# A change to a kernel

A Trainium2 kernel in raw Bass. Each change is traced through the code before it is run; then its result is given, and at the end why.

## The inputs

From the reference program:

~~~python
kernel_name = 'mk_gnn_resnorm_d4_gnn_r8_8fa63c'
~~~

The reference program's inputs, by name, type and shape:

~~~text
x: float32 [6250, 128]
src: int32 [106250]
dst: int32 [106250]
edge_attr_128: float32 [106250, 128]
edge_attr_16: float32 [106250, 16]
edge_attr_64: float32 [106250, 64]
L0_gnn_eps: float32 [4]
L0_gnn_W1: float32 [4, 128, 128]
L0_gnn_b1: float32 [4, 128]
L0_gnn_bn1_g: float32 [4, 128]
L0_gnn_bn1_b: float32 [4, 128]
L0_gnn_W2: float32 [4, 128, 128]
L0_gnn_b2: float32 [4, 128]
L0_gnn_bn2_g: float32 [4, 128]
L0_gnn_bn2_b: float32 [4, 128]
L0_gnn_obn_g: float32 [4, 128]
L0_gnn_obn_b: float32 [4, 128]
L0_gnn_ln_g: float32 [128]
L0_gnn_ln_b: float32 [128]
L0_gnn_fp_W1: float32 [128, 256]
L0_gnn_fp_b1: float32 [256]
L0_gnn_fp_ln1_g: float32 [256]
L0_gnn_fp_ln1_b: float32 [256]
L0_gnn_fp_W2: float32 [256, 128]
L0_gnn_fp_b2: float32 [128]
L0_gnn_fp_ln2_g: float32 [128]
L0_gnn_fp_ln2_b: float32 [128]
L1_gnn_W_S_w: float32 [128, 128]
L1_gnn_W_S_b: float32 [128]
L1_gnn_W_T_w: float32 [128, 128]
L1_gnn_W_T_b: float32 [128]
L1_gnn_T_w: float32 [128, 64]
L1_gnn_T_b: float32 [128]
L2_gnn_We: float32 [16, 128]
L2_gnn_be: float32 [128]
L2_gnn_W1: float32 [4, 128, 128]
L2_gnn_b1: float32 [4, 128]
L2_gnn_W2: float32 [4, 128, 128]
L2_gnn_b2: float32 [4, 128]
L2_gnn_gamma: float32 [4, 128]
L2_gnn_beta: float32 [4, 128]
L3_gnn_WQ: float32 [128, 128]
L3_gnn_WK: float32 [128, 128]
L3_gnn_WV: float32 [128, 128]
L3_gnn_WE: float32 [128, 128]
L3_gnn_bn_gamma: float32 [128]
L3_gnn_bn_beta: float32 [128]
~~~

## The kernel

This version passes the check below. Parts that the changes do not touch are left out, as marked.

~~~python
from contextlib import ExitStack
import numpy as np
import concourse.bass as bass
from concourse import mybir
F32, I32, U8, U16 = mybir.dt.float32, mybir.dt.int32, mybir.dt.uint8, mybir.dt.uint16
BF16 = mybir.dt.bfloat16
ALU, ACT = mybir.AluOpType, mybir.ActivationFunctionType
PE_E, DVE_E, SP_E = mybir.EngineType.PE, mybir.EngineType.DVE, mybir.EngineType.SP
ds = bass.ds
N, E, D = 6250, 106250, 128
P = 128
LAYERS = 4
# ... lines 13 to 20 left out
RING = 4
# ... lines 22 to 24 left out
NT = 125
NTILES = N // NT
BKT = NTILES + 1
NODES_PAD = BKT * P
UNIT = 4
GSLOTS = P * UNIT
GROUPS = ((E + (UNIT - 1) * NTILES * NTILES) // UNIT + NTILES * (P - 1)) // P + 1
Q = 8
COPIES = 16
TRIPS = -(-GROUPS // (2 * Q)) * 2
GROUPS = TRIPS * Q
UNITS = GROUPS * P
SLOTS = UNITS * UNIT
SURE = E // GSLOTS
GCOLS = -(-GROUPS // P)
HB = 8
PIECES = 8
PGROUPS = GROUPS // PIECES
# ... lines 43 to 48 stand in the diff
SWEEPS = NBLK // SLOTS_PS
AX = A64 + 2
REC = 328
AT_EH, AT_EA, AT_A64, AT_META = 0, D, 2 * D, 2 * D + AX
MSG_W = UNIT * D
ATT_W = UNIT * (D + AX)
XT, HT, AC, NA, RE = range(5)
def weight_columns():
    at, where = 0, {}
    for name, width in (("w1", LAYERS * D), ("w2", LAYERS * D), ("v1", LAYERS * D), ("v2", LAYERS * D),
                        ("f1", 2 * D), ("f2", 2 * D), ("ws", D), ("wt", D), ("we", D), ("kv", 2 * D), ("q", D)):
        where[name] = at
        at += width
    return where, at
def row_columns():
    at, where = 0, {}
    for name, width in (("ln_g", D), ("ln_b", D), ("f_b1", 2 * D), ("f_g1", 2 * D), ("f_h1", 2 * D),
                        ("f_b2", D), ("f_g2", D), ("f_h2", D), ("v_b2", LAYERS * D), ("gamma", LAYERS * D),
                        ("beta", LAYERS * D), ("eps", LAYERS)):
        where[name] = at
        at += width
    return where, at
# ... lines 71 to 75 left out
R_AT, R_N = row_columns()
C_AT, C_N = feature_columns()
def network(do):
# ... lines 79 to 82 left out
    for l in range(LAYERS):
        act = ACT.Identity if l == LAYERS - 1 else ACT.Relu
        do("edges", "sum", l)
        do("linear", [(("w1", l), AC)], ACT.Identity, f"b1{l}", HT, f"bn1_g{l}", f"bn1_b{l}")
        do("norm_linear", HT, AC, ("w2", l), f"b2{l}", f"bn2_g{l}", f"bn2_b{l}")
        do("norm_apply", HT, AC, act, (f"obn_g{l}", f"obn_b{l}"))
        do("norm_out", AC, HT, act, None)
    do("layer_norm", NA, D, ("ln_g", 0), ("ln_b", 0), False, AC, None, False)
# ... lines 91 to 94 left out
    do("linear_nat", [(AC, "f2", 0), (RE, "f2", D)], D, "f_b2", NA, None)
    do("load_x", HT)
    do("layer_norm", NA, D, ("f_g2", 0), ("f_h2", 0), True, None, None, False)
    do("add", NA, HT)
    do("layer_norm", NA, D, None, None, False, XT, None, False)
    do("edges", "attr", 0)
    do("linear", [(("ws", 0), XT), (("wt", 0), AC), ("attr", HT)], ACT.Relu, "s_b", AC, None, None)
    do("to_nat", AC, RE)
    do("add", RE, NA)
    do("layer_norm", RE, D, None, None, False, XT, None, False)
    do("copy", NA, RE)
    for l in range(LAYERS):
        do("edges", "msg", l)
        do("conv", l)
        do("layer_norm", NA, D, ("gamma", l), ("beta", l), False, XT if l < LAYERS - 1 else None, None, True)
    do("add", NA, RE)
    do("layer_norm", NA, D, None, None, False, XT, None, False)
# ... lines 112 to 116 left out
    do("norm_out", AC, HT, ACT.Identity, None)
    do("layer_norm", NA, D, None, None, False, None, "out", False)
# ... lines 119 to 128 left out
class Chain:
    def __init__(self, eng, sem):
        self.eng, self.sem, self.n, self.base, self.k = eng, sem, 0, None, 0
    def mark(self, ins):
        ins.then_inc(self.sem, 1)
# ... lines 134 to 137 left out
    def wait(self):
        self.eng.wait_ge(self.sem, self.n if self.base is None else self.base + self.k)
    def link(self, ins):
        self.mark(ins)
        self.wait()
    def trip(self, i, per):
        self.base, self.k = self.n + i * per, 0
    def leave(self, trips, per):
        assert self.k == per, (self.k, per)
        self.n, self.base = self.n + trips * per, None
def program(nc, A):
    ctx = ExitStack()
    with ctx:
        def sb(name, shape, dt=F32):
            return ctx.enter_context(nc.sbuf_tensor(name, shape, dt))
        def sem(name):
            return ctx.enter_context(nc.semaphore(name))
        def sems(name, n=RING):
            return [sem(f"{name}{k}") for k in range(n)]
        rec = nc.dram_tensor("rec", [SLOTS + GSLOTS, REC], F32).ap()
        pair_s = nc.dram_tensor("pair_s", [2 * UNITS, 2], I32).ap()
        node_row = {w: nc.dram_tensor(f"node_row_{w}", [UNITS], I32) for w in "ds"}
        msg_units = nc.dram_tensor("msg_units", [UNITS + P, MSG_W], F32).ap()
        att_units = nc.dram_tensor("att_units", [UNITS + P, ATT_W], F32).ap()
        tile_row = nc.dram_tensor("tile_row", [4, GCOLS, P], I32).ap()
# ... lines 163 to 169 left out
        big = sb("big", [P, 5 * NODES_PAD])
# ... lines 171 to 174 left out
        node = {w: sb(f"node_{w}", [P, GROUPS * UNIT], U8) for w in "ds"}
        unit_at = {w: sb(f"unit_at_{w}", [P, GROUPS], I32) for w in "ds"}
        src_at = sb("src_at", [P, GROUPS * UNIT], I32)
        tile_at = sb("tile_at", [1, 4, GROUPS], I32)
        last_at = sb("last_at", [1, BKT], I32)
        gath = sb("gath", [P, Q, MSG_W])
        onehot = sb("onehot", [P, RING, GSLOTS])
        row_b = sb("row_b", [P, 2 * Q // RING, RING * GSLOTS], U8)
        idx_ring = sb("idx_ring", [P, RING, PER], I32)
# ... lines 184 to 195 left out
        ps = ctx.enter_context(nc.psum_tensor("ps", [P, 8, 512], F32))
        def T(b, n=N, rows_=P):
            return big[0:rows_, b * NODES_PAD:b * NODES_PAD + n]
        def nat(b, w=D):
            return big[0:NT, b * NODES_PAD:b * NODES_PAD + NTILES * w].rearrange("p (t w) -> p t w", w=w)
        def weight(name, off=0, width=D):
            return weights[:, W_AT[name] + off:W_AT[name] + off + width]
        def row(name, width=D):
            name, l = name if isinstance(name, tuple) else (name, 0)
            at = R_AT[name] + l * D
            return rows[0:NT, at:at + width]
        def feat(name):
            return feats[:, C_AT[name]:C_AT[name] + 1]
        at = [0]
        def part_of_big(shape, start=None):
            if start is not None:
                at[0] = start
            n = int(np.prod(shape[1:]))
            v = big[0:shape[0], at[0]:at[0] + n]
            at[0] += n
            assert at[0] <= 5 * NODES_PAD
            if len(shape) == 5:
                v = v.rearrange("p (a b c d) -> p a b c d", a=shape[1], b=shape[2], c=shape[3])
            elif len(shape) == 4:
                v = v.rearrange("p (a b c) -> p a b c", a=shape[1], b=shape[2])
            elif len(shape) == 3:
                v = v.rearrange("p (a b) -> p a b", a=shape[1])
            return v
        meta_e = part_of_big([P, COLS, 3], HT * NODES_PAD).bitcast(I32)
        tiles_of_e = part_of_big([P, 2, COLS])
        tile_f = {w: tiles_of_e[:, k, :] for k, w in enumerate("ds")}
        oh_e = part_of_big([P, RING * PER * BKT]).bitcast(BF16)\
            .rearrange("p (r t k b) -> p r t k b", r=RING, t=2, k=PER)
        prod = part_of_big([P, PER, 2, BKT])
        look = part_of_big([P, PER, 2])
        rank_e = part_of_big([P, PER])
        unit_i = part_of_big([P, PER]).bitcast(I32)
        same = part_of_big([P, PER, PER * P])
        earlier = part_of_big([P, PER * P])
        lower = earlier[:, (PER - 1) * P:]
        before = part_of_big([P, P])
        ones = part_of_big([P, P])
        tab = part_of_big([BKT, 2, 2 * BKT])
        turned_e = part_of_big([BKT, 2, PER * P])
        tile_b = part_of_big([BKT, RING, PER * P // 4]).bitcast(U8)
        key_b = part_of_big([P, RING, PER * P // 2]).bitcast(U16)
        a16_w = part_of_big([A16_4, PER, D])
        assert at[0] <= NA * NODES_PAD
        blank = part_of_big([P, UNIT, REC], RE * NODES_PAD)
        attr_t = part_of_big([P, RING, PER * P])
        a16_t = gath[0:A16_4, 0:RING, 0:P]
        key_i = {w: part_of_big([P, COLS]).bitcast(I32) for w in "ds"}
        key_f = part_of_big([P, COLS])
        assert at[0] <= 5 * NODES_PAD
        rec_r = part_of_big([P, RING, PER, REC], XT * NODES_PAD)
        bucket = part_of_big([P, COLS])
        assert at[0] <= HT * NODES_PAD
        small = gath[:, 4:8, :].rearrange("p a b -> p (a b)")
        sm_at = [0]
        def of_small(shape):
# ... lines 256 to 258 left out
            assert sm_at[0] <= 4 * MSG_W
# ... lines 260 to 270 left out
        last_f = of_small([1, BKT])
        trash_at = of_small([P, 1])
        blank_at = sb("blank_at", [BKT, BKT], I32)
        tiles_i = sb("tiles_i", [P, 4, GCOLS], I32)
        oh_h = onehot[:, :, :].rearrange("p a b -> p (a b)")[:, 0:2 * 2 * HB * BKT]\
            .rearrange("p (r t k b) -> p r t k b", r=2, t=2, k=HB)
        keys_t = gath[:, 0, 0:P].bitcast(U16).rearrange("p (b e) -> p b e", b=2)
        dst_tiles_t = gath[:, 0, P:P + P // 2].bitcast(U8).rearrange("p (b e) -> p b e", b=2)
        src_v = gath[:, 1:3, :].rearrange("p a b -> p (a b)")[:, 0:COLS].bitcast(I32)
        meta_in = part_of_big([P, GROUPS, UNIT, 4], HT * NODES_PAD).bitcast(I32)
        pair = part_of_big([P, GROUPS, 2], AC * NODES_PAD).bitcast(I32)
        group_at = part_of_big([P, GROUPS]).bitcast(I32)
        pair_to = part_of_big([P, GROUPS]).bitcast(I32)
        pair_blank = row_b[:, 0:2, :].rearrange("p a b -> p (a b)")[:, 0:GROUPS * 8].bitcast(I32)\
            .rearrange("p (g w) -> p g w", w=2)
# ... lines 286 to 291 stand in the diff
        oht_r = weights[:, GROUPS * UNIT:GROUPS * UNIT + 2 * GSLOTS].rearrange("p (r k e) -> p r k e", r=2, k=PER)
        assert GROUPS * UNIT + 2 * GSLOTS <= W_AT["ws"]
        sc_r = gath[:, 4:8, :].rearrange("p r (h d) -> p r h d", d=DH)
        hots = onehot[:, :, 0:UNIT * NT].rearrange("p r (k e) -> p r k e", e=NT)
        ea_kept = sem("ea_kept")
        stage_done = sem("stage_done")
        keys_in, vals_in, loaded = sem("keys_in"), sem("vals_in"), sem("loaded")
        consts, pool_step = sem("consts"), sem("pool_step")
        dve_chain, score_chain = sem("dve_chain"), sem("score_chain")
        blank_made, zeroed, tail_blank = sem("blank_made"), sem("zeroed"), sem("tail_blank")
        keys_made, keys_turned, keys_kept, keys_out = sem("keys_made"), sem("keys_turned"), sem("keys_kept"), sems("keys_out", 2)
        hist_hot, hist_read = sem("hist_hot"), sem("hist_read")
        table_step, table_sums = sem("table_step"), sem("table_sums")
        rows_made, rows_moved = sem("rows_made"), sem("rows_moved")
        last_blank, unit_blank = sem("last_blank"), sem("unit_blank")
        pair_hot, turned, ranked = (sem(k) for k in ("pair_hot", "turned", "ranked"))
        run_ready, tab_kept, look_ready, looked = (sem(k) for k in ("run_ready", "tab_kept", "look_ready", "looked"))
        placed, rec_mm, rec_ready = sem("placed"), sem("rec_mm"), sem("rec_ready")
        att_in, att2_in, key_in, rec_out = sems("att_in"), sems("att2_in"), sems("key_in"), sems("rec_out")
        tile_in = sems("tile_in")
        meta_loaded = sems("meta_loaded", PIECES)
        pair_made, pair_out, rows_out, src_in = sem("pair_made"), sem("pair_out"), sem("rows_out"), sem("src_in")
        pair_in, words_made = sem("pair_in"), sem("words_made")
        stored, gathered, ea_in = (sems(k, Q) for k in ("stored", "gathered", "ea_in"))
# ... lines 316 to 321 stand in the diff
        attn_ready, score_ready, exp_done = sem("attn_ready"), sem("score_ready"), sem("exp_done")
        q_hot, q_rows = sem("q_hot"), sem("q_rows")
        kv_in, eh_in = sems("kv_in"), sems("eh_in")
        attn_hot, attn_sums = sem("attn_hot"), sem("attn_sums")
        q_row_in = sems("q_row_in", Q)
        hidden_full, hidden_free = sem("hidden_full"), sem("hidden_free")
        added = sem("added")
        ln_fifth = sem("ln_fifth")
        mm_full, mm_free = sem("mm_full"), sem("mm_free")
        act_blk = sem("act_blk")
        var_ready, std_ready = sem("var_ready"), sem("std_ready")
        stat_ready = sem("stat_ready")
        ln_part = sem("ln_part")
# ... lines 335 to 340 stand in the diff
            def do(kind, *args):
                names = [kind, (kind, args[0])] if kind == "edges" else [kind]
                if kind in ("linear", "to_nat", "to_t", "linear_nat", "norm_linear", "norm_out", "conv") \
                        or (kind == "layer_norm" and args[5] is not None):
                    names.append("blocks")
                if kind == "layer_norm" and args[2] is not None:
                    names.append("scaled")
                if kind in ("norm_linear", "norm_out", "norm_apply"):
                    names.append("applied")
                if kind == "load_x" or kind == "linear_nat" and args[4]:
                    names.append("io")
                if kind == "norm_out" and args[3] or kind == "layer_norm" and args[6]:
                    names.append("io_fifths")
                if kind in ("layer_norm", "attend", "norm_linear", "norm_apply") \
                        or (kind == "linear" and args[4] is not None):
# ... lines 356 to 369 left out
        def tiles_of(engine, which, g, count_):
            return nc.values_load_multi_w_load_instructions(
                tile_at[0:1, which, ds(g, count_)], engines=[engine], min_val=0, max_val=NODES_PAD - P,
                skip_runtime_bounds_check_because="they are tile numbers times a width")[1]
        SUM_D, SUM_S, NAT_D, NAT_S = range(4)
# ... lines 375 to 381 left out
        def _(sp):
            def setup(n):
# ... lines 384 to 386 left out
                for dst, src in ((weights[:, :], A["weights"]), (feats[:, :], A["feats"]),
                                 (rows[:, :], A["rows"].partition_broadcast(P)),
                                 (attr_w[:, :], A["attr_w"]),
                                 (nat(NA), A["x"].rearrange("(t p) w -> p t w", p=NT))):
# ... lines 391 to 411 left out
            def scatter(n):
# ... lines 413 to 417 left out
                def trip(i, first):
                    for q in range(RING):
# ... lines 420 to 424 left out
                        sp.dma_start(tile_b[:, q, :], dst_tile_row[cols].partition_broadcast(BKT)).then_inc(tile_in[q], 16)
                        sp.dma_start(key_b[:, q, :], key_row[cols].partition_broadcast(P)).then_inc(key_in[q], 16)
# ... lines 427 to 437 left out
            def metadata(n):
                for k in range(PIECES):
                    g = slice(k * PGROUPS, (k + 1) * PGROUPS)
                    for j in range(UNIT):
                        sp.dma_start(meta_in[:, g, j, :], rec_gpj[:, g, j, AT_META:AT_META + 4].bitcast(I32))\
                          .then_inc(meta_loaded[k], 16)
                sp.dma_start(T(XT), A["x_t"]).then_inc(src_in, 16)
                with nc.allow_non_contiguous_dma(reason="one word of each unit"):
                    sp.wait_ge(pair_made, PIECES)
                    sp.dma_start(node_row["d"].ap().rearrange("(g p) -> p g", p=P),
                                 node["d"][:, :].bitcast(I32)).then_inc(rows_out, 16)
# ... lines 449 to 455 left out
            def edges(n, way, l):
                w = own[way][0]
                base, laps_before = n["edges"] * GROUPS, n["edges"] * TRIPS
# ... lines 459 to 466 left out
                laps(sp, TRIPS // 2, lap)
                if n["edges"] == 0:
                    units_by = pair_s[0:UNITS, :].rearrange("(g p) w -> p g w", p=P)
                    with nc.allow_non_contiguous_dma(reason="one word of each unit"):
                        sp.dma_start(node["s"][:, :].bitcast(I32), units_by[:, :, 0]).then_inc(src_in, 16)
# ... lines 472 to 484 left out
                if way == "msg":
                    before_it = n["edges", way]
# ... lines 487 to 492 left out
                    rolled(sp, TRIPS, load_ea)
            def attn(n):
                def load_row(i, q):
                    sp.dma_start(row_b[:, q // RING, q % RING * GSLOTS:(q % RING + 1) * GSLOTS],
                                 node_bytes["d"][ds((i * Q + q) * GSLOTS, GSLOTS)].partition_broadcast(P))\
                      .then_inc(q_row_in[q], 16)
                def lap(i, first, last):
                    for q in range(Q):
# ... lines 501 to 507 left out
                        sp.dma_start(eh_r[:, q % RING, :, :], rec[ds(g * GSLOTS, GSLOTS), AT_EH:AT_EH + D]
# ... lines 509 to 511 left out
                laps(sp, TRIPS, lap)
            total = walk(sp, setup=setup, scatter=scatter, metadata=metadata, edges=edges, attn=attn)
            sp.wait_ge(stage_done, total)
        @block.gpsimd
        def _(pool):
# ... lines 517 to 562 left out
            def edges(n, way, l):
                w = own[way][2]
                base, laps_before = n["edges"] * GROUPS, n["edges"] * TRIPS
# ... lines 566 to 570 left out
                for q in range(Q):
                    pool.wait_ge(stored[q], 16 * (laps_before + TRIPS))
# ... lines 573 to 589 left out
            walk(pool, setup=setup, scatter=scatter, metadata=metadata, edges=edges, attn=attn)
        @block.tensor
        def _(pe):
# ... lines 593 to 644 left out
                            pe.matmul(ps[:, 4 + r, c], attr_t[:, q, c], weight("we"), start=True, stop=True)
                        pe.matmul(ps[:, 6 + r, :], a16_t[:, q, :], a16_w.rearrange("p k d -> p (k d)"), start=True, stop=True)\
                          .then_inc(rec_mm, 1)
                pe.wait_ge(loaded, 16 * (5 + PER))
                laps(pe, LOADS, lap)
            def edges(n, way, l):
                _, nat_row, _, _ = own[way]
                base, laps_before = n["edges"] * GROUPS, n["edges"] * TRIPS
                ring = unit_ring(way)
                def rows_of(i, first, last):
                    at_ = tiles_of(PE_E, nat_row, i * Q, Q)
                    for q in range(Q):
                        g, r = i * Q + q, q % RING
                        pe.wait_ge(row_hot, base + g + 1)
                        if not (first and q < RING):
# ... lines 660 to 668 stand in the diff
                        g, r = i * Q + q, q % RING
                        pe.wait_ge(onehot_ready, base + g + 1)
                        if way == "msg":
                            pe.wait_ge(msg_ready, n["edges", way] * GROUPS + g + 1)
                        else:
                            pe.wait_ge(gathered[q], 16 * (laps_before + i + 1))
                        if not (first and q < RING):
                            pe.wait_ge(seg_added, base + g - RING + 1)
                        for j in range(UNIT):
                            ins = pe.matmul(ps[:, RING + r, 0:NT], ring[:, q, j, 0:D], hots[:, r, j, :],
                                            start=j == 0, stop=j == UNIT - 1)
                        if way == "attr":
                            for j in range(UNIT):
                                ins = pe.matmul(ps[0:AX, RING + r, P:P + NT], a64_r[:, q, j, :], hots[:, r, j, :],
                                                start=j == 0, stop=j == UNIT - 1)
                        ins.then_inc(seg_done, 1)
                laps(pe, TRIPS, sums)
            def attn(n):
                def q_of(g, q, at_):
                    pe.wait_ge(q_hot, g + 1)
                    for k in range(PER):
                        last = pe.matmul(ps[:, 6 + q % 2, k * P:(k + 1) * P], oht_r[0:NT, q % 2, k, :],
                                         big[0:NT, ds(at_ + RE * NODES_PAD, P)], start=True, stop=True)
# ... lines 692 to 702 left out
                for q, at_ in enumerate(tiles_of(PE_E, NAT_D, 0, 2)):
                    q_of(q, q, at_)
                def lap(i, first, last):
                    at_ = tiles_of(PE_E, NAT_D, i * Q + 2, Q if not last else Q - 2)
                    for q in range(Q):
                        if not (last and q >= Q - 2):
                            q_of(i * Q + q + 2, (q + 2) % RING, at_[q])
                        if not (first and q == 0):
                            sums(i * Q + q - 1, (q - 1) % RING)
                laps(pe, TRIPS, lap)
# ... lines 713 to 743 left out
            def to_t(n, src, w, off, dst):
                def one(j, s):
                    for k in range(2):
                        at_ = src * NODES_PAD + off + (2 * j + k) * w
                        last = pe.transpose(ps[:, s, k * NT:(k + 1) * NT],
                                            big[0:NT, at_:at_ + D],
# ... lines 750 to 772 left out
            def layer_norm(n, b, w, g, h, relu, to, tab, have):
# ... lines 774 to 781 left out
                def one(j, s):
                    for k in range(2):
                        at_ = b * NODES_PAD + (2 * j + k) * w
                        last = pe.transpose(ps[:, s, k * NT:(k + 1) * NT], big[0:NT, at_:at_ + D], ident[0:NT, 0:NT])
                    return last
                blocks(n, one, fixed=True, ready=ready)
            def conv(n, l):
# ... lines 789 to 793 left out
                def one(j, s):
# ... lines 795 to 797 left out
                    for k in range(2):
                        last = pe.matmul(ps[0:NT, s, k * D:(k + 1) * D],
                                         T(HT)[:, j * BLK + k * NT:j * BLK + (k + 1) * NT], weight("v2", l * D),
# ... lines 801 to 804 left out
            walk(pe, buckets=buckets, scatter=scatter, edges=edges, attn=attn, linear=linear, to_nat=to_nat, to_t=to_t,
                 linear_nat=linear_nat, norm_linear=norm_linear, norm_out=norm_out, layer_norm=layer_norm, conv=conv)
        @block.scalar
        def _(act):
            def buckets(n):
                for b in range(-(-COLS // P)):
# ... lines 811 to 814 left out
                    act.activation(keys_t[0:w, b % 2, :], ps[0:w, 1 + b % 2, 0:P], ACT.Copy)
                    act.activation(dst_tiles_t[0:w, b % 2, :], ps[0:w, 1 + b % 2, P:2 * P], ACT.Copy).then_inc(keys_kept, 1)
# ... lines 817 to 822 left out
            def scatter(n):
                def keep_table(g, q, first):
# ... lines 825 to 827 left out
                    act.activation(tab[:, q % 2, 0:BKT], ps[0:BKT, 2, 0:BKT], ACT.Copy).then_inc(tab_kept, 1)
# ... lines 829 to 834 left out
                def evict(g, q):
                    act.wait_ge(rec_mm, g + 1)
                    r = q % 2
                    act.activation(rec_r[:, q, :, AT_EH:AT_EH + D], ps[:, 4 + r, :].rearrange("p (k f) -> p k f", f=D),
                                   ACT.Copy)
                    act.activation(rec_r[:, q, :, AT_EA:AT_EA + D], ps[:, 6 + r, :].rearrange("p (k f) -> p k f", f=D),
                                   ACT.Silu)
                    act.copy(rec_r[:, q, :, AT_META:AT_META + 3].bitcast(I32), meta_e[:, ds(g * PER, PER), :])\
# ... lines 843 to 847 left out
                            keep_table(g + 1, (q + 1) % RING, head == 0 and q == 0)
                        load_a64(g, q, None if head == 0 else i)
                        if q:
                            evict(g - 1, q - 1)
                        elif head != 0:
                            evict(g - 1, RING - 1)
                keep_table(0, 0, True)
                trip(0, 0, False)
                trip(1, 1, False)
                with act.Fori(2, LOADS - 1) as i:
                    trip(i, 2, False)
                trip(LOADS - 1, 2, True)
                evict(RING * LOADS - 1, RING - 1)
            def edges(n, way, l):
                w = own[way][0]
# ... lines 863 to 871 stand in the diff
                            act.wait_ge(rows_mm, base + i * (2 * Q) + h * Q + q + 1)
                            if not (first and h == 0):
                                act.wait_ge(stored[q], 16 * (laps_before + i * 2 + h))
                            act.activation(ring[:, q, :, 0:D], ps[:, q % RING, :].rearrange("p (k f) -> p k f", f=D),
                                           ACT.Copy).then_inc(evicted, 1)
                            if q % RING == 0 and not last:
                                act.wait_ge(row_hot, base + i * (2 * Q) + h * Q + q + RING)
                                load_rows(i + 1, (h * Q + q) // RING)
# ... lines 880 to 885 stand in the diff
                    for k in range(2 * Q // RING):
                        load_rows(0, k, own[PASSES[n["edges"] + 1]][0])
                if way == "msg":
                    with act.Fori(0, TRIPS) as i:
                        for q in range(Q):
                            act.wait_ge(msg_sum, n["edges", way] * GROUPS + Q * i + q + 1)
                            act.activation(gath[:, q, :], gath[:, q, :], ACT.Relu).then_inc(msg_ready, 1)
            def attn(n):
                def one_hots(g, q, wait):
                    if wait:
                        act.wait_ge(attn_sums, g - RING + 1)
                    for k in range(PER):
                        last = act.activation(hots[:, q, k, :], iota[:, 0:NT], ACT.Abs, scale=-1.0,
                                              bias=node_f[:, ds(g * PER + k, 1)])
                    last.then_inc(distances, 1)
# ... lines 901 to 935 left out
            def to_nat(n, src, dst):
                evacuate(n, lambda j, s: act.activation(
                    big[0:NT, ds(dst * NODES_PAD + j * 2 * D, 2 * D)], ps[0:NT, s, 0:2 * D], ACT.Copy), True)
            def to_t(n, src, w, off, dst):
                evacuate(n, lambda j, s: act.activation(T(dst)[:, ds(j * BLK, BLK)], ps[:, s, 0:BLK], ACT.Copy), True)
# ... lines 941 to 953 left out
            def store_fifth(tab, b, i):
                for p in MOST, REST:
                    act.dma_start(table[tab][ds(i * (FIFTH * NT), FIFTH * NT), :].rearrange("(t p) w -> p t w", p=NT)[p],
                                  big[p, ds(b * NODES_PAD + i * (FIFTH * D), FIFTH * D)]
# ... lines 958 to 962 left out
            def norm_out(n, src, dst, func, tab):
                base = n["blocks"] * NBLK
                def out(i):
                    for s in range(SLOTS_PS):
                        act.wait_ge(mm_full, base + SLOTS_PS * i + s + 1)
                        act.activation(big[0:NT, ds(NA * NODES_PAD + s * 2 * D + i * (SLOTS_PS * 2 * D), 2 * D)],
                                       ps[0:NT, s, 0:2 * D], ACT.Copy).then_inc(mm_free, 1)
                    if tab is not None:
                        act.wait_ge(mm_free, base + SLOTS_PS * i + SLOTS_PS)
                        store_fifth(tab, NA, i)
# ... lines 973 to 981 left out
            def layer_norm(n, b, w, g, h, relu, to, tab, have):
# ... lines 983 to 985 left out
                def out(i):
# ... lines 987 to 992 left out
                    if to is not None:
                        for s in range(SLOTS_PS):
                            act.wait_ge(mm_full, base + SLOTS_PS * i + s + 1)
                            act.activation(T(to)[:, ds(s * BLK + i * (SLOTS_PS * BLK), BLK)], ps[:, s, 0:BLK],
                                           ACT.Copy).then_inc(mm_free, 1)
                def fifth(i, first):
                    for k in range(FIFTH):
                        t = big[0:NT, ds(b * NODES_PAD + k * w + i * (FIFTH * w), w)]
# ... lines 1001 to 1011 left out
            def conv(n, l):
                for j in range(NBLK):
                    act.wait_ge(hidden_full, n["conv"] * NBLK + j + 1)
                    act.activation(T(HT)[:, j * BLK:(j + 1) * BLK], hid(j), ACT.Silu,
                                   bias=feat(f"v_b1{l}")).then_inc(hidden_free, 1)
            def linear_nat(n, terms, w, bias, dst, tab):
                if tab is None:
                    if bias == "f_b2":
                        for p in MOST, REST:
                            act.dma_start(nat(HT)[p], A["x"].rearrange("(t p) w -> p t w", p=NT)[p]).then_inc(io_done, 16)
# ... lines 1022 to 1028 left out
                act.nop(nofuse=True).then_inc(stage_done, 1)
            def load_x(n, b):
                act.wait_ge(io_done, 2 * 16 * (n["io"] + 1))
                act.nop(nofuse=True).then_inc(stage_done, 1)
            walk(act, buckets=buckets, scatter=scatter, edges=edges, attn=attn, linear=linear, to_nat=to_nat, to_t=to_t,
                 norm_apply=norm_apply, norm_linear=norm_linear, norm_out=norm_out, layer_norm=layer_norm,
                 attend=attend, conv=conv, linear_nat=linear_nat, load_x=load_x)
        @block.vector
        def _(dve):
            ch, sch = Chain(dve, dve_chain), Chain(dve, score_chain)
            def setup(n):
                dve.wait_ge(consts, 6)
                ch.mark(dve.memset(blank, 0.0))
                ch.link(dve.memset(a16_w, 0.0))
                dve.memset(one[:, :], 1.0)
                dve.memset(rec_r[:, :, :, AT_A64 + A64:AT_META], 1.0)
                dve.memset(rec_r[:, :, :, AT_META + 4:REC], 0.0)
                dve.memset(big[0:NT, NA * NODES_PAD + NTILES * D:(NA + 1) * NODES_PAD], 0.0)
                dve.memset(pair_blank[:, :, 0], -1)
                dve.memset(pair_blank[:, :, 1], UNITS)
                ch.link(dve.tensor_scalar(trash_at, part[:, :], float(UNITS), None, ALU.add))
                dve.memset(blank[:, :, AT_META + 1:AT_META + 3].bitcast(I32), 255)
                dve.tensor_copy(blank[:, :, AT_META + 3].bitcast(I32), trash_at.to_broadcast([P, UNIT])).then_inc(blank_made, 1)
                dve.nop(nofuse=True).then_inc(stage_done, 1)
            def buckets(n):
                dve.wait_ge(keys_in, 32)
                for w in "ds":
                    t = tile_f[w]
                    ch.link(dve.tensor_copy(key_f, key_i[w]))
                    ch.link(dve.tensor_scalar(t, key_f, 1.0 / NT, -0.5 * (NT - 1) / NT, ALU.mult, ALU.add))
                    ch.link(dve.tensor_scalar(t, t, MAGIC, None, ALU.add))
                    ch.link(dve.tensor_scalar(t, t, -MAGIC, None, ALU.add))
                    ch.link(dve.scalar_tensor_tensor(meta_e[:, :, 2 if w == "d" else 1], t, -float(NT), key_f,
                                                     ALU.mult, ALU.add))
                dve.scalar_tensor_tensor(bucket, tile_f["d"], 64.0, tile_f["s"], ALU.mult, ALU.add).then_inc(keys_made, 1)
                def trip(i, first):
                    for r in range(2):
                        if not first:
                            dve.wait_ge(hist_read, 2 * i + r - 1)
                        for k, w in enumerate("ds"):
                            last = dve.tensor_tensor(
# ... lines 1070 to 1083 left out
                ch.mark(dve.tensor_tensor(pre[:, :, :], hist_in[:, :, :], hist_u[:, :, :], ALU.subtract))
# ... lines 1085 to 1110 left out
                ch.link(dve.tensor_scalar(blank_f[:, :], blank_f[:, :], tr, None, ALU.subtract))
# ... lines 1112 to 1114 left out
                for k in range(2):
                    last = dve.tensor_tensor(tab[:, k, BKT:2 * BKT], ps[0:BKT, 6, 0:BKT], base_u[:, 0, :], ALU.subtract)
# ... lines 1117 to 1119 left out
            def scatter(n):
# ... lines 1121 to 1135 left out
                def lap(i, first, last_lap):
                    ch.trip(i, 4 * RING)
                    for q in range(RING):
# ... lines 1139 to 1148 left out
                        for k in range(PER):
                            last = dve.scalar_tensor_tensor(same[:, k, 0:(k + 1) * P], key_b[:, q, 0:(k + 1) * P],
# ... lines 1151 to 1165 left out
                        ch.mark(dve.tensor_tensor(rec_r[:, q, :, AT_META + 3].bitcast(I32), unit_i[:, :], look[:, :, 1], ALU.add))
# ... lines 1167 to 1176 left out
                    ch.link(dve.tensor_copy(unit_at["d"][:, g], meta_in[:, g, 0, 3]))
                    if k == 0:
                        dve.wait_ge(pool_step, 5)
                    ch.link(dve.scalar_tensor_tensor(pair_to[:, g], unit_at["d"][:, g], float(UNITS), group_at[:, g],
                                                     ALU.is_ge, ALU.mult))
                    ch.mark(dve.tensor_tensor(pair_to[:, g], pair_to[:, g], unit_at["d"][:, g], ALU.add))
                    dve.tensor_copy(pair_b[:, g, 0:UNIT], meta_in[:, g, :, 1])
                    dve.tensor_copy(node["d"][:, s].rearrange("p (g j) -> p g j", j=UNIT), meta_in[:, g, :, 2])
                    dve.tensor_copy(src_at[:, s].rearrange("p (g j) -> p g j", j=UNIT), meta_in[:, g, :, 0])\
                       .then_inc(pair_made, 1)
                dve.wait_ge(pair_in, 16)
                dve.tensor_copy(group_at.bitcast(U8).rearrange("p (g w) -> p g w", w=UNIT), pair_b[:, :, 0:UNIT])\
                   .then_inc(words_made, 1)
            def edges(n, way, l):
# ... lines 1191 to 1209 stand in the diff
                    dve.tensor_copy(T(AC), T(XT))
                else:
                    dve.memset(T(AC), 0.0)
                    dve.memset(T(HT, NODES_PAD, AX), 0.0)
                ch.link(dve.memset(T(AC, NODES_PAD)[:, N:], 0.0))
                def one_hots(g, r, fresh):
                    if not fresh:
                        dve.wait_ge(seg_done, base + g - RING + 1)
                    dve.tensor_tensor(hots[:, r, :, :], iota[:, 0:NT].unsqueeze(1).to_broadcast([P, UNIT, NT]),
                                      node[w][:, ds(g * UNIT, UNIT)].unsqueeze(2).to_broadcast([P, UNIT, NT]),
                                      ALU.is_equal).then_inc(onehot_ready, 1)
                def message(i, q):
                    dve.wait_ge(gathered[q], 16 * (laps_before + i + 1))
                    dve.wait_ge(ea_in[q], 16 * (n["edges", way] * TRIPS + i + 1))
                    dve.tensor_tensor(gath[:, q, :], gath[:, q, :], ea_r[:, q, :], ALU.add).then_inc(msg_sum, 1)
                def add(g, r, at_, first):
                    dve.wait_ge(seg_done, base + g + 1)
                    if not first:
                        dve.wait_ge(seg_added, base + g)
                    a = big[:, ds(at_ + AC * NODES_PAD, NT)]
                    ins = dve.tensor_tensor(a, a, ps[:, RING + r, 0:NT], ALU.add)
                    if way == "attr":
# ... lines 1232 to 1238 stand in the diff
                one_hots(1, 1, True)
                if way == "msg":
                    dve.tensor_tensor(nat(NA), nat(NA), row(("v_b2", l)).unsqueeze(1).to_broadcast([NT, NTILES, D]),
                                      ALU.add)
                    message(0, 0)
                    message(0, 1)
                def lap(i, first, last):
                    at_ = tiles_of(DVE_E, sum_row, i * Q, Q)
                    for q in range(Q):
                        g = i * Q + q
                        if not (last and q >= Q - 2):
                            one_hots(g + 2, (q + 2) % RING, first and q < 2)
                        if way == "msg" and not (last and q >= Q - 2):
                            message(i + (q + 2) // Q, (q + 2) % Q)
                        add(g, q % RING, at_[q], first and q == 0)
                laps(dve, TRIPS, lap)
                dve.wait_ge(seg_added, base + GROUPS)
                dve.nop(nofuse=True).then_inc(stage_done, 1)
            def attn_prep(n):
                dve.memset(big[0:NT, RE * NODES_PAD + NTILES * D:(RE + 1) * NODES_PAD], 0.0)
                dve.tensor_copy(node_f, node["d"][:, :]).then_inc(stage_done, 1)
            def attn(n):
                lag = 3
                dve.memset(T(AC, NODES_PAD), 0.0)
                ch.link(dve.memset(T(HT, NODES_PAD), 0.0))
                two = big[:, :].rearrange("p (b n) -> p b n", b=5)
                def q_one_hots(i, q):
                    dve.wait_ge(q_row_in[q], 16 * (i + 1))
                    dve.tensor_scalar(oht_r[0:NT, q % 2, :, :],
                                      row_b[0:NT, q // RING, q % RING * GSLOTS:(q % RING + 1) * GSLOTS]
# ... lines 1269 to 1272 left out
                def add(g, q, at_):
                    dve.wait_ge(attn_sums, g + 1)
                    ch.wait()
                    a = two[:, HT:AC + 1, ds(at_, NT)]
# ... lines 1277 to 1298 left out
                def lap(i, first, last):
                    ch.trip(i, Q)
                    sch.trip(i, 3 * Q)
                    if not first:
                        ch.k -= lag
                        at_ = tiles_of(DVE_E, SUM_D, i * Q - lag, Q)
                    else:
                        at_ = (0,) * lag + tuple(tiles_of(DVE_E, SUM_D, 0, Q - lag))
                    for q in range(Q):
# ... lines 1308 to 1316 left out
                        if not (first and q < lag):
                            add(g - lag, (q - lag) % RING, at_[q])
                q_one_hots(0, 0)
                q_one_hots(0, 1)
                laps(dve, TRIPS, lap)
                ch.k += lag
                ch.leave(TRIPS, Q)
                ch.n -= lag
                sch.leave(TRIPS, 3 * Q)
                times_scores(GROUPS - 1, RING - 1)
                at_ = tiles_of(DVE_E, SUM_D, GROUPS - lag, lag)
                for k in range(lag):
                    add(GROUPS - lag + k, (GROUPS - lag + k) % RING, at_[k])
                ch.wait()
                dve.nop(nofuse=True).then_inc(stage_done, 1)
            def bn_finish(n, g, b):
# ... lines 1333 to 1338 left out
                dve.tensor_tensor(shift[:, 0:1], feat(b), mv[:, 0:1], ALU.subtract).then_inc(stage_done, 1)
# ... lines 1340 to 1376 left out
            def conv(n, l):
                base = n["blocks"] * NBLK
                with dve.Fori(0, SWEEPS) as i:
                    ch.trip(i, 2 * SLOTS_PS)
                    for s in range(SLOTS_PS):
                        dve.wait_ge(mm_full, base + SLOTS_PS * i + s + 1)
                        at_ = NA * NODES_PAD + s * 2 * D + i * (SLOTS_PS * 2 * D)
                        d = big[0:NT, ds(at_, 2 * D)]
                        dve.tensor_tensor(d, d, ps[0:NT, s, 0:2 * D], ALU.add).then_inc(mm_free, 1)
                        dve.wait_ge(mm_free, base + SLOTS_PS * i + s + 1)
                        for k in range(2):
                            ch.mark(dve.bn_stats(stats[0:NT, ds((s * 2 + k) * 6 + i * (SLOTS_PS * 12), 6)],
                                                 big[0:NT, ds(at_ + k * D, D)]))
# ... lines 1390 to 1392 left out
            def linear_nat(n, terms, w, bias, dst, tab):
                base = n["blocks"] * NBLK
                with dve.Fori(0, SWEEPS) as i:
                    for s in range(SLOTS_PS):
                        dve.wait_ge(mm_full, base + SLOTS_PS * i + s + 1)
                        d = big[0:NT, ds(dst * NODES_PAD + s * 2 * w + i * (SLOTS_PS * 2 * w), 2 * w)]
                        p_ = ps[0:NT, s, 0:2 * w]
                        if bias is None:
                            ins = dve.tensor_copy(d, p_)
                        else:
                            ins = dve.tensor_tensor(d.rearrange("p (t w) -> p t w", w=w),
                                                    p_.rearrange("p (t w) -> p t w", w=w),
                                                    row(bias, w).unsqueeze(1).to_broadcast([NT, 2, w]), ALU.add)
                        ins.then_inc(mm_free, 1)
# ... lines 1407 to 1409 left out
            def layer_norm(n, b, w, g, h, relu, to, tab, have):
                if not have:
                    with dve.Fori(0, 5) as i:
                        ch.trip(i, NTILES // 5)
                        for k in range(NTILES // 5):
                            ch.mark(dve.bn_stats(stats[0:NT, ds(k * 6 + i * (NTILES // 5 * 6), 6)],
                                                 big[0:NT, ds(b * NODES_PAD + k * w + i * (NTILES // 5 * w), w)]))
# ... lines 1417 to 1421 left out
                ch.mark(dve.tensor_tensor(dif, me, mo, ALU.subtract))
# ... lines 1423 to 1432 left out
                for i in range(5):
# ... lines 1434 to 1438 left out
                    last = dve.tensor_tensor(x, x, row(h, w).unsqueeze(1).to_broadcast([NT, k, w]), ALU.add)
# ... lines 1440 to 1451 left out
            def attend(n):
                ch.link(dve.tensor_scalar(T(HT), T(HT), ATTN_EPS, None, ALU.add))
                ch.link(dve.reciprocal(T(HT), T(HT)))
                ch.link(dve.tensor_tensor(T(AC), T(AC), T(HT), ALU.mult))
# ... lines 1456 to 1463 left out
            walk(dve, setup=setup, buckets=buckets, scatter=scatter, metadata=metadata,
                 edges=edges, attn_prep=attn_prep, attn=attn, linear=linear, norm_apply=norm_apply,
# ... lines 1466 to 1517 left out
~~~

## The check

Each version is built for the chip and then run in the instruction-level simulator with its race detector on. The run must end, and the outputs must be finite and agree with the reference within bounds. A version can fail by a data race, a semaphore race, a deadlock, NaN or inf, wrong values, a read of memory that it has not written, or a refusal by the build. The simulator fills memory that was never written with NaN and refuses most reads of bytes that still belong to an earlier tile.

## Change 1, to the kernel above

~~~diff
--- before.py
+++ after.py
@@ -43,6 +43,8 @@
 ATRIPS = GROUPS // RING
 assert E_PAD - E <= GSLOTS and GROUPS % PIECES == 0 and GROUPS % RING == 0 and TILES * P // NT == NTILES
 MAGIC = 12582912.0
+PARTS = 4
+assert NODES_PAD % (2 * PARTS) == 0
 BLK = 2 * NT
 NBLK = N // BLK
 SLOTS_PS = 5
@@ -286,6 +288,11 @@
         att_r = part_of_big([P, Q, ATT_W], RE * NODES_PAD)
         a64_r = att_r[:, :, MSG_W:].rearrange("p r (k f) -> p r k f", f=AX)
         ea_r = part_of_big([P, Q, MSG_W], HT * NODES_PAD)
+        x_pieces = part_of_big([P, 3, NODES_PAD // 2], HT * NODES_PAD).bitcast(BF16)
+        x_rest = part_of_big([P, 2, NODES_PAD // PARTS])
+        assert at[0] <= NA * NODES_PAD
+        big16 = big[:, :].bitcast(BF16)
+        hots_t = onehot[:, :, :].bitcast(BF16)[:, :, 0:GSLOTS]
         kv_r = part_of_big([P, RING, PER, 2 * D], NA * NODES_PAD)
         eh_r = part_of_big([P, RING, PER, D])
         node_f = weights[:, 0:GROUPS * UNIT]
@@ -316,6 +323,8 @@
         a64_kept = sem("a64_kept")
         row_in = sems("row_in", 2 * Q // RING)
         row_hot, rows_mm, evicted = sem("row_hot"), sem("rows_mm"), sem("evicted")
+        row_spread = sem("row_spread")
+        high_cut, middle_cut, rest_made, low_cut = (sem(k) for k in ("high_cut", "middle_cut", "rest_made", "low_cut"))
         onehot_ready, seg_done, seg_added = sem("onehot_ready"), sem("seg_done"), sem("seg_added")
         msg_sum, msg_ready = sem("msg_sum"), sem("msg_ready")
         distances = sem("distances")
@@ -335,6 +344,10 @@
         io_done = sem("io_done")
         fifth_stored = sem("fifth_stored")
         block = ctx.enter_context(nc.Block())
+        def x_part(k):
+            return big[0:NT, NA * NODES_PAD + k * (NODES_PAD // PARTS):NA * NODES_PAD + (k + 1) * (NODES_PAD // PARTS)]
+        def piece(which, k):
+            return x_pieces[0:NT, which, k * (NODES_PAD // PARTS):(k + 1) * (NODES_PAD // PARTS)]
         def walk(eng, **mine):
             seen = {}
             stage = [0]
@@ -660,9 +673,14 @@
                             pe.wait_ge(evicted, base + g - RING + 1)
                         for j in range(UNIT):
                             c = slice(j * P, (j + 1) * P)
-                            ins = pe.matmul(ps[:, r, c], onehot[0:NT, r, c], big[0:NT, ds(at_[q] + NA * NODES_PAD, D)],
-                                            start=True, stop=True)
+                            for k in range(3):
+                                ins = pe.matmul(ps[:, r, c], hots_t[0:NT, r, c],
+                                                big16[0:NT, ds(at_[q] + (2 * HT + k) * NODES_PAD, D)],
+                                                start=k == 0, stop=k == 2)
                         ins.then_inc(rows_mm, 1)
+                pe.wait_ge(high_cut, PARTS * (n["edges"] + 1))
+                pe.wait_ge(middle_cut, PARTS * (n["edges"] + 1))
+                pe.wait_ge(low_cut, PARTS * (n["edges"] + 1))
                 laps(pe, TRIPS, rows_of)
                 def sums(i, first, last):
                     for q in range(Q):
@@ -863,9 +881,9 @@
                 base, laps_before = n["edges"] * GROUPS, n["edges"] * TRIPS
                 ring = unit_ring(way)
                 def load_rows(i, k, w=w):
-                    act.dma_start(row_b[:, k, :],
+                    act.dma_start(row_b[0:P:32, k, :],
                                   node_bytes[w][ds(i * (2 * Q * GSLOTS) + k * RING * GSLOTS, RING * GSLOTS)]
-                                  .partition_broadcast(P)).then_inc(row_in[k], 16)
+                                  .partition_broadcast(P // 32)).then_inc(row_in[k], 16)
                 def keep_rows(i, first, last):
                     for h in range(2):
                         for q in range(Q):
@@ -880,6 +898,13 @@
                 if n["edges"] == 0:
                     for k in range(2 * Q // RING):
                         load_rows(0, k)
+                cut_before = PARTS * n["edges"]
+                for k in range(PARTS + 1):
+                    if k < PARTS:
+                        act.activation(piece(0, k), x_part(k), ACT.Copy).then_inc(high_cut, 1)
+                    if k:
+                        act.wait_ge(rest_made, cut_before + k)
+                        act.activation(piece(1, k - 1), x_rest[0:NT, (k - 1) % 2, :], ACT.Copy).then_inc(middle_cut, 1)
                 laps(act, TRIPS // 2, keep_rows)
                 if n["edges"] + 1 < len(PASSES):
                     act.wait_ge(row_hot, base + GROUPS)
@@ -1191,19 +1216,40 @@
                 _, _, w, sum_row = own[way]
                 base, laps_before = n["edges"] * GROUPS, n["edges"] * TRIPS
                 ring = unit_ring(way)
+                SETS = 2 * Q // RING
+                def spread(i, k):
+                    dve.wait_ge(row_in[k], 16 * (n["edges"] * (TRIPS // 2) + i + 1))
+                    words = row_b[:, k, :].bitcast(I32)
+                    dve.stream_shuffle(words, words, [0] * 32).then_inc(row_spread, 1)
                 def row_hots(i, first, last):
                     for h in range(2):
                         for q in range(Q):
+                            k = (h * Q + q) // RING
                             if q % RING == 0:
-                                dve.wait_ge(row_in[(h * Q + q) // RING], 16 * (n["edges"] * (TRIPS // 2) + i + 1))
+                                dve.wait_ge(row_spread, n["edges"] * (GROUPS // RING) + i * SETS + k + 1)
                             g, r = i * (2 * Q) + h * Q + q, q % RING
                             if not (first and h == 0 and q < RING):
                                 dve.wait_ge(rows_mm, base + g - RING + 1)
-                            dve.tensor_scalar(onehot[0:NT, r, :].rearrange("p (j u) -> p j u", u=P),
-                                              row_b[0:NT, (h * Q + q) // RING, q % RING * GSLOTS:(q % RING + 1) * GSLOTS]
+                            dve.tensor_scalar(hots_t[0:NT, r, :].rearrange("p (j u) -> p j u", u=P),
+                                              row_b[0:NT, k, q % RING * GSLOTS:(q % RING + 1) * GSLOTS]
                                               .rearrange("p (u j) -> p j u", j=UNIT), part[0:NT, 0:1], None,
                                               ALU.is_equal).then_inc(row_hot, 1)
+                            if q % RING == 1 and not (last and k == SETS - 1):
+                                spread(i + (k + 1) // SETS, (k + 1) % SETS)
+                cut_before = PARTS * n["edges"]
+                for k in range(PARTS + 1):
+                    if k < PARTS:
+                        dve.wait_ge(high_cut, cut_before + k + 1)
+                        if k >= 2:
+                            dve.wait_ge(low_cut, cut_before + k - 1)
+                        dve.tensor_tensor(x_rest[0:NT, k % 2, :], x_part(k), piece(0, k), ALU.subtract).then_inc(rest_made, 1)
+                    if k:
+                        dve.wait_ge(middle_cut, cut_before + k)
+                        dve.tensor_tensor(piece(2, k - 1), x_rest[0:NT, (k - 1) % 2, :], piece(1, k - 1), ALU.subtract)\
+                           .then_inc(low_cut, 1)
+                spread(0, 0)
                 laps(dve, TRIPS // 2, row_hots)
+                dve.wait_ge(rows_mm, base + GROUPS)
                 if way == "sum":
                     dve.tensor_scalar(T(AC), T(XT), eps1[:, l:l + 1], None, ALU.mult)
                 elif way == "msg":
@@ -1232,7 +1278,6 @@
                         z = big[0:AX, ds(at_ + HT * NODES_PAD, NT)]
                         ins = dve.tensor_tensor(z, z, ps[0:AX, RING + r, P:P + NT], ALU.add)
                     ins.then_inc(seg_added, 1)
-                dve.wait_ge(rows_mm, base + GROUPS)
                 if w == "s":
                     dve.wait_ge(src_in, 16 * 3)
                 one_hots(0, 0, True)
~~~

### Trace

1. The hunks in order.
 - Constants: PARTS=4, and an assert on NODES_PAD.
 - Views: x_pieces (3 bf16 planes from HT), x_rest (2 fp32 buffers), big16, hots_t (bf16 over onehot).
 - Semaphores: row_spread, high_cut, middle_cut, rest_made, low_cut.
 - Helpers: x_part, piece.
 - PE: three bf16 matmuls per unit slot into banks 0-3, plus three waits.
 - ACT: load_rows fills 4 partitions of row_b instead of 128; the high and middle cuts are added.
 - DVE: stream_shuffle spreads row_b; one-hots are written as bf16; rest and low cuts are added; the wait on rows_mm moves before the AC/HT writes.

2. Sizes. NTILES=50, BKT=51, NODES_PAD=6528. 6528 % 8 = 0, so the assert holds. GROUPS starts as (113750//4 + 6350)//128 + 1 = 272; TRIPS=34; GROUPS=272. x_pieces takes 3*3264 = 9792 fp32 columns from HT and x_rest takes 2*1632 = 3264, ending at HT+13056, which is exactly NA. The `assert at[0] <= NA * NODES_PAD` holds with equality. No new SBUF is allocated.

3. Does big16 address the planes? The bf16 offset `(2 * HT + k) * NODES_PAD` is fp32 column HT*6528 + k*3264. `piece(which, k)` has plane pitch 6528 bf16 elements, the same. at_ for a NAT row is tile times 128 elements, at most 6400; 6400+128 = 6528 stays inside a plane.

4. Are x_part columns 6400..6527 of NA written? setup has `dve.memset(big[0:NT, NA * NODES_PAD + NTILES * D:(NA + 1) * NODES_PAD], 0.0)`, for 125 partitions, and x_part reads 0:NT. kv_r and eh_r start at NA; even at PER=4 they take 4096+2048 = 6144 columns, short of the tail. So the tail is initialised.

5. Is x in NA landed before ACT's first cut? PE does `pe.wait_ge(loaded, 16 * (5 + PER))` before its scatter laps, and ACT's evict waits rec_mm, which follows. ACT's cuts come after scatter in its own stream, so the load is ordered. DVE reads x_part after high_cut, hence later still.

6. Pass 0 overwrites the metadata storage. meta_in is HT[0:4352], under pieces 0 and 1; pair, group_at and pair_to are AC[0:1088], under piece 2. Could a metadata DMA still be reading them? ACT's first act in pass 0 is load_rows from node_bytes, with no wait printed just before it, so an order against the metadata stage must come from walk, whose body is left out. The tail of SP's metadata is left out too. No printed line shows an unordered read, and the verdict cannot rest on the hidden ones.

7. Are HT or AC live across any edges pass? In "sum", AC is rewritten from XT and HT is the output of the following linear. In "attr", both are memset after the rows. In "msg", AC is copied from XT, and HT holds ea_r. Nothing carried is lost. The moved `dve.wait_ge(rows_mm, base + GROUPS)` now stands before `T(AC)` and `T(HT)` are written, so PE has finished reading the planes. It still precedes `one_hots(0, 0, True)`, which overwrites onehot.

8. ea_r against the planes: it covers HT[0:4096]. `rolled(sp, TRIPS, load_ea)` follows `laps(sp, TRIPS // 2, lap)`, the storing laps. Their waits are left out, but a store of ring rows has to follow evicted, which follows rows_mm. No printed line contradicts that.

9. Cut handshake by hand, pass 0.
 - ACT: high0, high1, then waits rest_made 1.
 - DVE: waits high 1, rest0 (rest_made 1); waits high 2, rest1 (2); waits middle 1.
 - ACT: middle0 (1), high2, waits rest_made 2, middle1.
 - DVE: low0 (low_cut 1); k=2 waits high 3 and low_cut 1, then reuses x_rest[0].
 ACT's read of x_rest[0] was covered by the middle wait.
 - k=3 needs low_cut 2, made at k=2. k=4 waits middle 4 and makes low 4.
 Each semaphore gains 4, matching `PARTS * (n["edges"] + 1)`. No cycle. low reads x_rest after middle_cut, which follows rest_made, so DVE's read after its own write is ordered.

10. PSUM. For each j, start is at k=0 and stop at k=2 on slice c of bank r. A start clears the bank's written bits but not its data, as the Trainium skill states for PSUM. Slices already finished are not accumulated again, and each triple is consecutive, so the sums are right. Both operands are bf16 and start at partition 0.

11. Precision: high, middle and low carry about 8 bits each, and the remainders are exact fp32 subtractions. One-hot products are exact and accumulate in fp32, so x is recovered almost to fp32.

12. row_b. `row_b[0:P:32, k, :]` fills partitions 0, 32, 64, 96; the DMA steps partitions in dim 0 and is a 4-row copy with full count 16. `stream_shuffle(words, words, [0] * 32)` copies lane 0 of each quadrant to 32 lanes, so partitions 0..124 all get the row.

13. The shuffle also reads partitions 1..31 of each quadrant. Were they written? pair_blank covers only 2176 bytes, so sets 2 and 3 and most of set 1 are unwritten in pass 0 as far as printed lines show. The view is I32, in which the NaN fill is an ordinary integer, and mask 0 selects no such lane, so nothing of it reaches an output. A stricter check of written bytes would object here; this is the largest doubt.

14. Are packed words exact? Four node bytes make an int32 above 2^24, and the Trainium skill says the Vector engine's fp32 arithmetic is exact for integers only below 2^24. A shuffle does no arithmetic, and the skill's advice to copy bf16 data as INT32 treats such moves as bit preserving. It does not speak of shuffle conversion, so some doubt remains.

15. row_spread counts: spread(0,0), then one at each q%4==1 except the very last: 1+67 = 68 = GROUPS//RING. Trip i, set k waits 68n+4i+k+1, matching issue order. A middle trip: at set 3 of trip i, spread(i+1,0) waits row_in[0] at 16*(17n+i+2). ACT issues that load after row_hot reaches base+16i+4, which set 0 has already given. No cycle. Trip 16, set 3 issues none.

16. WAR on row_b: the next load of set k waits row_hot for all four groups of that set, which follow its spread. The next pass's loads wait row_hot base+GROUPS. On hots_t, each reuse waits rows_mm g-RING+1; across passes, the seg_added wait covers PE's reads of hots.

17. In msg, DVE adds v_b2 into NA after the cuts; ACT's reads of x_part were waited on through high_cut. Ordered.

18. Weighing: counts and handshakes close on printed lines. The riskiest new access is the in-place shuffle over partly unwritten row_b, closed by the I32 view with mask `[0] * 32`; next is the overwrite of metadata storage, whose order lies in hidden lines. The forecast is a pass.

Verdict before the run: it passes the check (chance of passing: 68 in 100).

### Result

The version read memory that it had not written, or went out of bounds.

~~~text
RuntimeError: Attempt to read data for sbuf tensor row_b (id: 20) accessed memory that's partially uninitialized
~~~

## Trying a fix

Step 13 found this fault in its doubt: the message's partially uninitialized `row_b` is read by `stream_shuffle`. Masking does not exempt the read. A repair must write the bytes past `GROUPS * 8` on all partitions; `setup` can do so once, beside `pair_blank`, before a chain wait.

~~~diff
--- before.py
+++ after.py
@@ -1070,4 +1070,5 @@
                 dve.memset(rec_r[:, :, :, AT_META + 4:REC], 0.0)
                 dve.memset(big[0:NT, NA * NODES_PAD + NTILES * D:(NA + 1) * NODES_PAD], 0.0)
+                dve.memset(row_b[:, :, :].rearrange("p a b -> p (a b)")[:, GROUPS * 8:].bitcast(I32), 0)
                 dve.memset(pair_blank[:, :, 0], -1)
                 dve.memset(pair_blank[:, :, 1], UNITS)
~~~

`row_b` holds 8192 bytes per partition; `pair_blank` writes 2176 and the new memset the other 6016, a whole number of words, without overlap. The chain link that follows orders it before `blank_made`, and no semaphore count or space total changes. The remaining risks are a second fault behind this one: the shuffle's treatment of packed words, or the planes overwriting metadata storage whose ordering rests on left-out lines. A pass is more likely than not. Chance of passing: 72 in 100.

The patched version passed the check.

The run confirms that writing the remaining 6016 bytes per partition ends the refusal, and no second fault showed in the simulator; the patched version was not run on a chip. The patch only quiets the check: mask `[0] * 32` hands on the same lanes as before. It gives up no part of the change, adds one `memset` in `setup`, and leaves the narrowed load and the in-place shuffle as they were. The try's "must write the bytes past `GROUPS * 8` on all partitions" was too strict: the load itself fills partitions 0, 32, 64 and 96, so only the partitions it skips lacked those bytes, and a load of all partitions would also have written them.

## Why change 1 failed

The check's list decides the case: the shuffle's read of memory that was never written fails, whatever the shuffle does with the values. Before the change, `.partition_broadcast(P)` wrote every partition that the one-hots read. The likely first offender is the spread of set 1, with 128 bytes written and 1920 not in each partition that the load skips. By the code, the memset changes no row that the shuffle hands on; no run on a chip is shown.

The trace in hindsight. Step 13 went wrong. It found the right bytes: "sets 2 and 3 and most of set 1 are unwritten in pass 0". It then closed with "mask 0 selects no such lane, so nothing of it reaches an output". That answers whether the values matter, while the check refuses the read itself. The I32 view was also taken as a shield, although the refusal goes by written bytes and not by NaN values.

Setting the full operand `row_b[:, k, :]` against the 2176 bytes of `pair_blank` was enough to forecast this failure. Step 18 repeated the closure and built its forecast on it.

Of the other recounts, GROUPS 272, the planes with `x_rest` ending at NA, the 68 spreads and the cut handshake hold. Step 14's doubt about packed words is not borne out in the simulator, since the patched version keeps the same I32 shuffle and passes. That settles nothing for the chip.

To carry over. When a load is narrowed to a few partitions and a shuffle over the whole tile fills the rest in place, count which bytes of the shuffle's full input operand were written before its first run. Under this check, lanes the mask never selects still count as read.
